# A change to a kernel

A Trainium2 kernel in raw Bass. Each change is traced through the code before it is run; then its result is given, and at the end why.

## The inputs

The reference program's inputs, by name, type and shape:

~~~text
x: float32 [16, 256, 256]
ctx_1024: float32 [16, 256, 256]
mask_BxS2_if1: int32 [16, 256]
L0_attn_w_qkv: float32 [768, 256]
L0_attn_w_proj: float32 [256, 256]
L0_attn_q_norm_w: float32 [16]
L0_attn_k_norm_w: float32 [16]
L0_xattn_Wq: float32 [256, 256]
L0_xattn_Wk: float32 [256, 256]
L0_xattn_Wv: float32 [256, 256]
L0_xattn_Wo: float32 [256, 256]
L0_ffn_routing_token: float32 [256]
L0_ffn_gamma_l: float32 [256]
L0_ffn_w1_l: float32 [128, 256]
L0_ffn_b1_l: float32 [128]
L0_ffn_w2_l: float32 [256, 128]
L0_ffn_b2_l: float32 [256]
L0_ffn_gamma_h: float32 [256]
L0_ffn_w1_h: float32 [1024, 256]
L0_ffn_b1_h: float32 [1024]
L0_ffn_w2_h: float32 [256, 1024]
L0_ffn_b2_h: float32 [256]
~~~

## The kernel

This version passes the check below. Parts that the changes do not touch are left out, as marked.

~~~python
from contextlib import ExitStack
import numpy as np
import concourse.bass as bass
from concourse import mybir
B, T, D, H = 16, 256, 256, 16
HD = D // H
P = 128
TT = T // P
C = D // P
HC = P // HD
TERMS_Q = (0, 0, 0, 1, 1, 2)
TERMS_K = (0, 1, 2, 0, 1, 0)
NPROD = len(TERMS_Q) * HD
ROW_BIAS = NPROD
ROW_MAX = NPROD + 1
K_MAX = ROW_MAX
K_ALL = ROW_MAX + 3
VW = 32
HG = 4
NG = H // HG
FCH = 9
LIGHT = FCH - 1
BIG = -1e30
NORM_EPS, LN_EPS = 1e-6, 1e-5
def build(nc, io):
    f32, bf16, i32 = mybir.dt.float32, mybir.dt.bfloat16, mybir.dt.int32
    f32r = mybir.dt.float32r
    ALU, ACT, AX = mybir.AluOpType, mybir.ActivationFunctionType, mybir.AxisListType
    ctx = ExitStack()
    with ctx:
        def sb(name, shape, dt=f32):
            return ctx.enter_context(nc.sbuf_tensor(name, shape, dt))
        def sem(name):
            return ctx.enter_context(nc.semaphore(name))
        wqk1 = [sb(f"wqk1{part}", [P, C, 2 * D], f32r) for part in ("high", "low")]
        wv1 = [sb(f"wv1{part}", [P, C, D], f32r) for part in ("high", "low")]
        wo1 = sb("wo1", [P, C, D])
        wq2 = sb("wq2", [P, C, D])
        wk2 = [sb(f"wk2{part}", [P, C, D], f32r) for part in ("high", "low")]
        wv2 = [sb(f"wv2{part}", [P, C, D], f32r) for part in ("high", "low")]
        wo2 = sb("wo2", [P, C, D])
        w1h = sb("w1h", [P, C, FCH * P], f32r); w1l = sb("w1l", [P, C, FCH * P], f32r); w2 = sb("w2", [P, FCH, D])
        b1 = sb("b1", [P, FCH]); b2sum = sb("b2sum", [P, D])
        gam = sb("gam", [P, 2, C])
        cs = sb("cs", [P, TT, 2, HD // 2])
        nw = sb("nw", [P, 2, HD])
        ropeC = sb("ropeC", [P, TT, 2, HD]); ropeS = sb("ropeS", [P, TT, 2, HD])
        idf = sb("idf", [P, P]); idb = sb("idb", [P, P], bf16)
        cmask = sb("cmask", [P, 2, P])
        cmaskb = sb("cmaskb", [P, 2, P], bf16)
        maski = sb("maski", [B, T], i32); maskf = sb("maskf", [B, T]); maskb = sb("maskb", [B, T], bf16)
        xT = sb("xT", [P, C, T]); xTp = [sb(f"xT{part}", [P, C, T], f32r) for part in ("high", "low")]
        ctxT = sb("ctxT", [P, C, T]); ctxp = [sb(f"ctx{part}", [P, C, T], f32r) for part in ("high", "low")]
        x1T = sb("x1T", [P, C, T])
        xnh = sb("xnh", [P, C, T], f32r); xnl = sb("xnl", [P, C, T], f32r)
        x0 = sb("x0", [P, TT, D]); x1c = sb("x1c", [P, TT, D])
        y = [None, sb("y1", [P, TT, D]), sb("y2", [P, TT, D]), sb("y3", [P, TT, D])]
        st = [None] + [sb(f"st{a}", [P, TT, 6]) for a in (1, 2, 3)]
        mv = [None] + [sb(f"mv{a}", [P, TT, 2]) for a in (1, 2, 3)]
        rstd = [None] + [sb(f"rstd{a}", [P, TT]) for a in (1, 2, 3)]
        ve = [None] + [sb(f"ve{a}", [P, TT]) for a in (1, 2, 3)]
        xo = [None, sb("x1", [P, TT, D]), sb("x2", [P, TT, D]), sb("x3", [P, TT, D])]
        sq = sb("sq", [P, TT, 2 * D]); ss = sb("ss", [P, TT, 2 * H]); rr = sb("rr", [P, TT, 2 * H]); ms = sb("ms", [P, TT, 2 * H]); nt = sb("nt", [P, TT, 2 * H])
        qn = sb("qn", [P, TT, 2 * D]); rot = sq; qc = sb("qc", [P, TT, 2 * D]); qr = sb("qr", [P, TT, 2 * D])
        xn = sb("xn", [P, TT, D])
        part2 = sb("part2", [P, TT]); ss2 = sb("ss2", [P, TT])
        x2b = sb("x2b", [P, TT, D]); rr2 = sb("rr2", [P, TT]); ssm = sb("ssm", [P, TT])
        warm = sb("warm", [P, 1])
        minus_half = sb("minus_half", [P, TT])
        nat = [None] + [[sb(f"nat{a}{s}", [P, 3, C * T], bf16) for s in "qk"] for a in (1, 2)]
        rest = sb("rest", [P, C * T])
        stk = [None] + [[sb(f"stk{a}{s}", [K_ALL, H, T], bf16) for s in "qk"] for a in (1, 2)]
        va1 = [sb(f"va1{n}", [P, TT, H, VW]) for n in "ab"]; va2 = sb("va2", [P, TT, H, VW])
        mx3 = sb("mx3", [P, H, 3])
        mx2 = sb("mx2", [P, TT, H])
        nm = [None] + [sb(f"nm{a}", [P, TT, H]) for a in (1, 2)]
        nr = [None] + [sb(f"nr{a}", [P, TT, H]) for a in (1, 2)]
        mp = [None] + [sb(f"mp{a}", [P, TT, 3, H], bf16) for a in (1, 2)]
        mT = [None] + [sb(f"mT{a}", [3 * H, T], bf16) for a in (1, 2)]
        pr = sb("pr", [P, 2 * HG, 3 * P])
        oT = sb("oT", [P, NG, T])
        rden = [None] + [sb(f"rden{a}", [P, TT, H]) for a in (1, 2)]
        on = sb("on", [P, TT, D])
        onT = [None] + [sb(f"onT{a}", [P, C, T]) for a in (1, 2)]
        g = sb("g", [P, FCH, T])
        b2 = y[3]
        staged = pr[:, :, :].rearrange("p h t -> p (h t)")
        wqk1raw = staged[:, 0:2 * C * D].rearrange("p (c n) -> p c n", c=C)
        wv1raw = staged[:, 2 * C * D:3 * C * D].rearrange("p (c n) -> p c n", c=C)
        wk2raw, wv2raw = [staged[:, n * C * D:(n + 1) * C * D].rearrange("p (c n) -> p c n", c=C) for n in (3, 4)]
        w1raw = g[:, :, :].rearrange("p j t -> p (j t)").rearrange("p (c n) -> p c n", c=C)
        kb = nc.dram_tensor("kb", [B, T], bf16)
        bank = [ctx.enter_context(nc.psum_tensor(f"bank{i}", [P, 512], f32)) for i in range(8)]
        bankb = [bk[:, :].bitcast(bf16) for bk in bank]
        OT_BANK, FFN_BANK = 3, 4
        QK1_BANK, V_BANK = (4, 7), (None, 5, 7)
        X1T_BANK, XNT_BANK = 6, 7
        MAX_BANK = (None, 3, 7)
        TOK_BANK = (None, (6, 7), (5, 7))
        DIM_BANK = (None, 5, 5)
        PROJ_BANK = (None, 6, 7)
        SPLIT_BANK = (None, (5, 6), (6, 5))
        HIDDEN_BANK = (4, 3)
        def two(name):
            return [None, sem(name + "1"), sem(name + "2")]
        s_xhigh = sem("xT_high_ready"); s_xlow = sem("xT_low_ready"); s_whalf = sem("self_weights_halved"); s_chalf = sem("cross_weights_halved"); s_chigh = sem("ctx_high_ready"); s_clow = sem("ctx_low_ready")
        s_wqk1 = sem("wqk1_loaded"); s_wself = sem("self_weights_loaded"); s_wcross = sem("cross_weights_loaded"); s_wffn = sem("ffn_weights_loaded")
        s_const = sem("consts_ready"); s_mask = sem("keybias_step"); s_rows = sem("fixed_rows_ready")
        s_table = sem("rope_table_step"); s_scaled = sem("ffn_weights_scaled"); s_halved = sem("w1_high_ready"); s_w1 = sem("w1_halves_ready"); s_xnhigh = sem("xn_high_ready")
        s_kb = sem("keybias_stored"); s_pool = sem("pool_step")
        s_xT = sem("xT_loaded"); s_ctxT = sem("ctxT_loaded"); s_x0 = sem("x0_loaded")
        s_qk1 = sem("qk1_ready"); s_sq = sem("squares_ready"); s_ss = sem("dve_ss");
        s_qn = sem("qn_ready"); s_rot = sem("pool_rot"); s_rope = sem("rope_ready")
        s_v = two("v_ready"); s_va = two("va_ready")
        s_nat = two("nat_ready"); s_hi = two("hi_ready"); s_rest = two("dve_rest"); s_mid = two("dve_mid")
        s_split = two("split_ready"); s_stk = two("stack_loaded")
        s_s = two("scores_ready"); s_mx = two("max_ready"); s_nm = two("dve_nm"); s_mp = two("maxparts_ready")
        s_mt = two("maxT_ready"); s_mT = two("maxT_copied"); s_ml = two("max_loaded")
        s_st = two("scoresT_ready"); s_exp = two("exp_ready"); s_prob = two("probs_ready")
# ... lines 120 to 132 left out
        def wait(eng, s, value):
            if isinstance(value, int) and value <= 0:
                return
            eng.wait_ge(s, value)
        def wait_apart(eng, *waits):
            for s, value in waits:
                wait(eng, s, value)
        def tokens(dram, b):
            return dram[bass.ds(b, 1)].rearrange("o (t p) d -> p (o t) d", p=P)
        def dims(dram, b):
            return dram[bass.ds(b, 1)].rearrange("o (c p) t -> p (o c) t", p=P)
        def first(b):
            return isinstance(b, int) and b == 0
        def starting(b):
            return b == 0
        def live(b):
            return not isinstance(b, int) or 0 <= b < B
        def iterations(step):
            for i in range(-2, B + 4):
                step(i)
        turns = [turn for i in range(B + 1) for turn in (("S", 1, i), ("S", 2, i - 1), ("T", 1, i), ("T", 2, i - 1))
                 if 0 <= turn[2] < B]
        RING = (0, 1, 2)
        def ring_bank(kind, a, b, h):
            return bank[RING[(H * turns.index((kind, a, b)) + h) % len(RING)]]
        def wait_ring(eng, kind, a, b, h):
            tile = H * turns.index((kind, a, b)) + h - len(RING)
            if tile >= 0:
                before, a0, b0 = turns[tile // H]
                eng.wait_ge((s_mx if before == "S" else s_exp)[a0], H * b0 + tile % H + 1)
        def values_of(a, b):
            return va1[b % 2] if a == 1 else va2
        h2 = HD // 2
        def rotate(eng, ops, b):
            for t in range(TT):
# ... lines 168 to 173 left out
                for s in range(2):
                    ops.tensor_tensor(qc[:, t, s * D:(s + 1) * D].rearrange("p (h d) -> p h d", d=HD),
                                    qn[:, t, s * D:(s + 1) * D].rearrange("p (h d) -> p h d", d=HD),
                                    ropeC[:, t, s:s + 1, :].to_broadcast([P, H, HD]), ALU.mult)
                    for half in range(2):
                        last = ops.tensor_tensor(rv[:, s, :, half, :], qv[:, s, :, 1 - half, :],
                                               ropeS[:, t, s:s + 1, half * h2:(half + 1) * h2]
                                               .to_broadcast([P, H, h2]), ALU.mult)
                last.then_inc(s_rot, 1)
                eng.wait_ge(s_rot, n + 1)
# ... lines 184 to 192 left out
            def load(dst, src, s):
                sp.dma_start(dst, src).then_inc(s, 16)
# ... lines 195 to 203 left out
            def stack_parts(a, b, nth, s):
                terms = (TERMS_Q, TERMS_K)[s]
                for part, ready in ((0, s_hi[a]), (1, s_mid[a]), (2, s_split[a])):
                    sp.wait_ge(ready, 2 * b + nth + 1)
                    for r in range(len(terms)):
                        if terms[r] == part:
                            load(stk[a][s][r * HD:(r + 1) * HD, :, :], nat[a][s][:, part, :], s_stk[a])
            def stacks(a, b):
                wait(sp, s_st[a], H * b)
                if a == 2:
                    if first(b):
                        sp.wait_ge(s_rows, 5)
                    load(stk[2][1][ROW_BIAS:ROW_BIAS + 1, :, :],
                         kb.ap()[bass.ds(b, 1), :].rearrange("o (h t) -> o h t", h=1).to_broadcast([1, H, T]), s_stk[2])
                for nth, s in enumerate((None, (0, 1), (1, 0))[a]):
                    stack_parts(a, b, nth, s)
            def maxima(a, b):
                sp.wait_ge(s_mT[a], b + 1)
                load(stk[a][0][ROW_MAX:ROW_MAX + 3, :, :], mT[a][:, :], s_ml[a])
# ... lines 223 to 247 left out
        def _(pe):
            def mm(out, lhsT, rhs, start, stop, check=False):
                return nc.tensor.matmul(out, lhsT, rhs, start=start, stop=stop, skip_group_check=check)
            def tok_proj(out, src, t, w, lo, n):
                for c in range(C):
                    last = mm(out, src[:, c, t * P:(t + 1) * P], w[:, c, lo:lo + n], c == 0, c == C - 1)
                return last
            def halves_proj(out, src, t, w):
                products = [(x, y, c) for x, y in ((src[0], w[0]), (src[0], w[1]), (src[1], w[0])) for c in range(C)]
                for n, (x, y, c) in enumerate(products):
                    last = mm(out, x[:, c, t * P:(t + 1) * P], y[:, c, :], n == 0, n == len(products) - 1)
                return last
            def dim_proj(out, w, lo, src):
                for c in range(C):
                    last = mm(out, w[:, c, lo:lo + P], src[:, c, :], c == 0, c == C - 1)
                return last
            def four_transposes(k, src):
                for c in range(C):
                    for t in range(TT):
                        last = nc.tensor.transpose(bank[k][:, c * T + t * P:c * T + (t + 1) * P],
                                                   src[:, t, c * P:(c + 1) * P], idf[:, :])
                return last
            def qk1(b, t):
                pe.wait_ge(s_xlow, b + 1)
                wait(pe, s_qn, TT * b)
                if t == 0 and live(b - 5):
                    pe.wait_ge(s_y[3], b - 4)
                if t == 1 and live(b - 2):
                    pe.wait_ge(s_on[1], TT * (b - 1))
                halves_proj(bank[QK1_BANK[t]][:, :], xTp, t, wqk1).then_inc(s_qk1, 1)
            def v1(b):
                if first(b):
                    pe.wait_ge(s_whalf, 4)
                if live(b - 2):
                    pe.wait_ge(s_onT[1], b - 1)
                elif live(b - 1):
                    pe.wait_ge(s_rest[1], 2 * (b - 1) + 1)
                for t in range(TT):
                    last = halves_proj(bank[V_BANK[1]][:, t * D:(t + 1) * D], xTp, t, wv1)
                last.then_inc(s_v[1], 1)
            def transpose_x1(b):
                pe.wait_ge(s_x[1], TT * (b + 1))
                four_transposes(X1T_BANK, xo[1]).then_inc(s_x1t, 1)
# ... lines 291 to 304 left out
            def v2(b):
                if live(b - 1):
                    pe.wait_ge(s_y[2], b)
                elif live(b + 2):
                    pe.wait_ge(s_qn, TT * (b + 3))
                for t in range(TT):
                    last = halves_proj(bank[V_BANK[2]][:, t * D:(t + 1) * D], ctxp, t, wv2)
                last.then_inc(s_v[2], 1)
            def q2(b):
                pe.wait_ge(s_x1T, b + 1)
                for c in range(C):
                    last = dim_proj(bank[SPLIT_BANK[2][0]][:, c * T:(c + 1) * T], wq2, c * P, x1T)
                last.then_inc(s_nat[2], 1)
            def transpose_xn(b):
                pe.wait_ge(s_xn, TT * (b + 1))
                if live(b + 1):
                    pe.wait_ge(s_mT[2], b + 2)
                four_transposes(XNT_BANK, xn).then_inc(s_xnt, 1)
            def hidden(b, j):
                if j == 0:
                    if first(b):
                        pe.wait_ge(s_w1, 1)
                    pe.wait_ge(s_xnT, b + 1)
                    if live(b + 4):
                        pe.wait_ge(s_qn, TT * (b + 4) + 1)
                    else:
                        wait(pe, s_y[3], b)
                elif j == 1:
                    if live(b + 1):
                        pe.wait_ge(s_oT[2], NG * (b + 2))
                    else:
                        wait(pe, s_g, FCH * b)
                else:
                    pe.wait_ge(s_g, FCH * b + j - 1)
                out = bank[HIDDEN_BANK[j % 2]][:, 0:T]
                products = [(w, x, c) for w, x in ((w1h, xnh), (w1h, xnl), (w1l, xnh)) for c in range(C)]
                for n, (w, x, c) in enumerate(products):
                    last = mm(out, w[:, c, j * P:(j + 1) * P], x[:, c, :], n == 0, n == len(products) - 1)
                last.then_inc(s_h, 1)
            def transpose_qk1(b):
                pe.wait_ge(s_rope, TT * (b + 1))
                if live(b - 3):
                    pe.wait_ge(s_onT[2], b - 2)
                pe.wait_ge(s_va[1], b + 1)
                four_transposes(SPLIT_BANK[1][0], qr[:, :, 0:D]).then_inc(s_nat[1], 1)
                if live(b - 2):
                    pe.wait_ge(s_rest[2], 2 * (b - 1))
                wait(pe, s_rest[1], 2 * b)
                four_transposes(SPLIT_BANK[1][1], qr[:, :, D:2 * D]).then_inc(s_nat[1], 1)
            def scores(a, b, h):
                if h == 0:
                    if first(b):
                        pe.wait_ge(s_rows, (None, 3, 5)[a])
                    pe.wait_ge(s_stk[a], 16 * NSTK[a] * (b + 1))
                wait_ring(pe, "S", a, b, h)
                out = ring_bank("S", a, b, h)
                q, kk = stk[a]
                on_pe = a in MASKED_ON_PE
                if on_pe:
                    blocks = out[:, 0:3 * P].rearrange("p (k t) -> p k t", k=3)
                    mm(blocks[:, 0:3:2, :], idb[:, :], cmaskb[:, :, :], True, False, True)
                mm(out[:, 0:P], q[0:K_MAX, h, 0:P], kk[0:K_MAX, h, 0:P], not on_pe, not on_pe, True)
                mm(out[:, P:3 * P], q[0:K_MAX, h, P:T], kk[0:K_MAX, h, :], not on_pe, True, True)\
                    .then_inc(s_s[a], 1)
            def transpose_max(a, b):
                pe.wait_ge(s_mp[a], b + 1)
                if a == 2:
                    pe.wait_ge(s_va[2], b + 1)
                else:
                    if live(b - 3):
                        pe.wait_ge(s_g, FCH * (b - 3) + LIGHT)
                    if live(b - 2):
                        pe.wait_ge(s_oT[2], NG * (b - 1))
                    wait(pe, s_oT[1], NG * b)
                for t in range(TT):
                    last = nc.tensor.transpose(bankb[MAX_BANK[a]][0:3 * H, t * P:(t + 1) * P], mp[a][:, t, :, :], idb[:, :])
                last.then_inc(s_mt[a], 1)
            def scores_t(a, b, h):
                if h == 0:
                    pe.wait_ge(s_ml[a], 16 * (b + 1))
                wait_ring(pe, "T", a, b, h)
                out = ring_bank("T", a, b, h)
                q, kk = stk[a]
                mm(out[:, 0:T], kk[0:K_ALL, h, 0:P], q[0:K_ALL, h, :], True, True)
                mm(out[:, T:3 * P], kk[0:K_ALL, h, P:T], q[0:K_ALL, h, P:T], True, True).then_inc(s_st[a], 1)
            def values(a, b, gr):
                pe.wait_ge(s_prob[a], H * b + HG * (gr + 1))
                if gr == 0:
                    pe.wait_ge(s_va[a], b + 1)
                    if a == 1:
                        pe.wait_ge(s_mT[1], b + 1)
                    elif live(b + 1):
                        pe.wait_ge(s_oT[1], NG * (b + 2))
                    elif live(b - 2):
                        pe.wait_ge(s_g, FCH * (b - 1))
                else:
                    pe.wait_ge(s_oT[a], NG * b + gr)
                v = values_of(a, b)
                for key in range(2):
                    for j in range(HG):
                        h = HG * gr + j
                        out = bank[OT_BANK][VW * j:VW * (j + 1), :]
                        if key == 0:
                            mm(out[:, 0:T], v[:, 0, h, :], pr[:, h % (2 * HG), 0:T], True, False, True)
                        else:
                            last = mm(out[:, P:T], v[:, 1, h, :], pr[:, h % (2 * HG), T:3 * P], False, True, True)
                last.then_inc(s_pv[a], 1)
            def out_tokens(a, b):
                pe.wait_ge(s_oT[a], NG * (b + 1))
                for t in range(TT):
                    if a == 1 and t == 0:
                        if live(b + 1):
                            pe.wait_ge(s_rest[1], 2 * (b + 2))
                        else:
                            pe.wait_ge(s_rest[2], 2 * b)
                    elif a == 1:
# ... lines 421 to 426 left out
                    elif t == 0:
                        if live(b + 3):
                            pe.wait_ge(s_va[1], b + 4)
                        elif live(b + 1):
                            pe.wait_ge(s_onT[1], b + 2)
                        else:
                            wait(pe, s_onT[2], b)
                    else:
                        if live(b + 3):
                            pe.wait_ge(s_qn, TT * (b + 4))
                        elif live(b + 1):
                            pe.wait_ge(s_on[1], TT * (b + 2))
                        else:
                            wait(pe, s_xnT, b)
                    for gr in range(NG):
# ... lines 442 to 444 left out
            def out_dims(a, b):
                pe.wait_ge(s_on[a], TT * (b + 1))
                if a == 1:
                    pe.wait_ge(s_rest[2], 2 * b + 1)
                four_transposes(DIM_BANK[a], on).then_inc(s_ont[a], 1)
            def out_proj(a, b):
                if first(b):
                    pe.wait_ge(s_wcross, 16 * N_CROSS)
                pe.wait_ge(s_onT[a], b + 1)
                for t in range(TT):
                    last = tok_proj(bank[PROJ_BANK[a]][:, t * D:(t + 1) * D], onT[a], t, (None, wo1, wo2)[a], 0, D)
                last.then_inc(s_o[a], 1)
            def ffn_out(b, t, j):
                if t == 0 and j == 0:
                    pe.wait_ge(s_g, FCH * (b + 1))
                last = mm(bank[FFN_BANK][:, t * D:(t + 1) * D], g[:, j, t * P:(t + 1) * P], w2[:, j, :],
                          j == 0, j == FCH - 1)
                if t == TT - 1 and j == FCH - 1:
                    last.then_inc(s_o[3], 1)
            def phase(heads, others):
                for h in range(H + 1):
                    for other in others.get(h, []):
                        other()
                    if heads and h < H:
                        heads(h)
            def step(i):
                s, c, f, l = i, i - 1, i - 2, i - 3
                others = {}
                def add(at, fn, *args):
                    others.setdefault(at, []).append(lambda: fn(*args))
# ... lines 475 to 484 left out
                if live(l):
                    for j in range(FCH):
                        add(HIDDEN_AT[j], hidden, l, j)
                phase((lambda h: scores(1, s, h)) if live(s) else None, others)
                others = {}
                if live(i + 1):
# ... lines 491 to 495 left out
                if live(l):
                    for j in range(FCH):
                        add(FFN0_AT[j], ffn_out, l, 0, j)
                phase((lambda h: scores(2, c, h)) if live(c) else None, others)
                others = {}
                if live(c):
# ... lines 502 to 507 left out
                if live(s):
                    for gr in range(NG - 1):
                        add(HG * gr + VALUES_AFTER, values, 1, s, gr)
                phase((lambda h: scores_t(1, s, h)) if live(s) else None, others)
                others = {}
                if live(s):
# ... lines 514 to 526 left out
                if live(c):
                    for gr in range(NG - 1):
                        add(HG * gr + VALUES_AFTER, values, 2, c, gr)
                phase((lambda h: scores_t(2, c, h)) if live(c) else None, others)
            pe.wait_ge(s_whalf, 2)
            pe.wait_ge(s_const, 1)
            iterations(step)
        @block.scalar
        def _(act):
            def copy(out, in_):
                return nc.scalar.activation(out, in_, ACT.Copy)
            def copy_v(a, b):
                act.wait_ge(s_v[a], b + 1)
                wait(act, s_pv[a], NG * (b - 1) if a == 1 else NG * b)
                copy(values_of(a, b)[:, :, :, 0:HD], bank[V_BANK[a]][:, :].rearrange("p (t h d) -> p t h d", t=TT, h=H))\
                    .then_inc(s_va[a], 1)
            def copy_dims(dst, k):
                return copy(dst[:, :, :], bank[k][:, :].rearrange("p (c t) -> p c t", c=C))
            def copy_out(a, b):
                act.wait_ge(s_ont[a], b + 1)
                wait(act, s_o[a], b)
                copy_dims(onT[a], DIM_BANK[a]).then_inc(s_onT[a], 1)
            def copy_group(a, b, gr):
                act.wait_ge(s_pv[a], NG * b + gr + 1)
                wait(act, s_ott[a], TT * b)
                if a == 1:
                    wait(act, s_ott[2], TT * (b - 1))
                else:
                    wait(act, s_ott[1], TT * (b + 2) if live(b + 1) else TT * B)
                copy(oT[:, gr, :], bank[OT_BANK][:, 0:T]).then_inc(s_oT[a], 1)
            def copy_x1(b):
                act.wait_ge(s_x1t, b + 1)
                wait(act, s_nat[2], 2 * b)
                copy_dims(x1T, X1T_BANK).then_inc(s_x1T, 1)
            def copy_xn(b):
                act.wait_ge(s_xnt, b + 1)
                wait(act, s_h, FCH * b)
                copy_dims(xnh, XNT_BANK).then_inc(s_xnhigh, 1)
            def high_ctx(b):
                act.wait_ge(s_ctxT, 16 * (b + 1))
                wait(act, s_v[2], b)
                copy(ctxp[0][:, :, :], ctxT[:, :, :]).then_inc(s_chigh, 1)
            def high_x(b):
                act.wait_ge(s_xT, 16 * (b + 1))
                wait(act, s_v[1], b)
                copy(xTp[0][:, :, :], xT[:, :, :]).then_inc(s_xhigh, 1)
            def exponential(a, b, h):
# ... lines 574 to 579 left out
                elif live(b + 1):
                    act.wait_ge(s_pv[1], NG * (b + 1) + 3 + h // HG)
                else:
                    act.wait_ge(s_pv[2], NG * (b - 1) + 3 + h // HG)
                nc.scalar.activation(pr[:, h % (2 * HG), :], ring_bank("T", a, b, h)[:, 0:3 * P], ACT.Exp, scale=HD ** -0.5)\
                    .then_inc(s_exp[a], 1)
            def gelu(b, j):
                act.wait_ge(s_h, FCH * b + j + 1)
                if j == 0:
                    if first(b):
                        act.wait_ge(s_wffn, 16 * N_FFN)
                        act.wait_ge(s_w1, 1)
                    wait(act, s_o[3], b)
                nc.scalar.activation(g[:, j, :], bank[HIDDEN_BANK[j % 2]][:, 0:T], ACT.Gelu, bias=b1[:, j:j + 1])\
                    .then_inc(s_g, 1)
            def load_ffn():
                load(w1raw[:, :, 0:LIGHT * P], io["w1h"].rearrange(chunks, p=P), s_wffn)
                load(w1raw[:, :, LIGHT * P:FCH * P], io["w1l"].rearrange(chunks, p=P), s_wffn)
                load(w2[:, 0:LIGHT, :], io["w2h"].rearrange(chunks, p=P), s_wffn)
                load(w2[:, LIGHT, :], io["w2l"], s_wffn)
                load(b1[:, 0:LIGHT], io["b1h"], s_wffn)
                load(b1[:, LIGHT:FCH], io["b1l"], s_wffn)
                load(gam[:, :, :], io["gam"], s_wffn)
                load(b2[:, :, :], io["b2"].rearrange("(o s) d -> o s d", o=1).to_broadcast([P, 2, D]), s_wffn)
# ... lines 604 to 658 left out
            def squares(b, t):
                act.wait_ge(s_qk1, TT * b + t + 1)
                wait(act, s_ss, TT * b)
                wait(act, s_rope, TT * b)
                nc.scalar.activation(sq[:, t, :], bank[QK1_BANK[t]][:, :], ACT.Square).then_inc(s_sq, 1)
            def high_part(a, b, s, nth):
                act.wait_ge(s_nat[a], 2 * b + nth + 1)
                wait(act, s_stk[a], 16 * NSTK[a] * b)
                copy(nat[a][s][:, 0, :], bank[SPLIT_BANK[a][s]][:, :]).then_inc(s_hi[a], 1)
            def load(dst, src, s):
                act.dma_start(dst, src).then_inc(s, 16)
            chunks = "(c p) n -> p c n"
            for w, name in ((wk2raw, "wk2"), (wv2raw, "wv2"), (wo1, "wo1"), (wq2, "wq2"), (wo2, "wo2")):
                load(w[:, :, :], io[name].rearrange(chunks, p=P), s_wcross)
            act.wait_ge(s_const, 1)
            iterations(step)
        @block.vector
        def _(dve):
            V = nc.vector
            def take_rest(a, b, s, nth):
                dve.wait_ge(s_hi[a], 2 * b + nth + 1)
                n = nat[a][s]
                if nth == 1:
                    dve.wait_ge(s_split[a], 2 * b + 1)
                elif a == 1:
                    wait(dve, s_split[2], 2 * (b - 1))
                elif live(b + 1):
                    dve.wait_ge(s_split[1], 2 * (b + 2))
                else:
                    dve.wait_ge(s_split[2], 2 * b)
                V.tensor_tensor(rest[:, :], bank[SPLIT_BANK[a][s]][:, :], n[:, 0, :], ALU.subtract)\
                    .then_inc(s_rest[a], 1)
            def split_rest(a, b, s, nth):
                n = nat[a][s]
                dve.wait_ge(s_rest[a], 2 * b + nth + 1)
                V.tensor_copy(n[:, 1, :], rest[:, :]).then_inc(s_mid[a], 1)
                dve.wait_ge(s_mid[a], 2 * b + nth + 1)
                V.tensor_tensor(n[:, 2, :], rest[:, :], n[:, 1, :], ALU.subtract).then_inc(s_split[a], 1)
            def split(a, b, s, nth):
                take_rest(a, b, s, nth)
                split_rest(a, b, s, nth)
            cm = cmask[:, :, :].rearrange("p k t -> p (k t)")
            def maxima(a, b, between):
                for h in range(H):
                    if h in between:
                        between[h]()
                    scored = ring_bank("S", a, b, h)
                    dve.wait_ge(s_s[a], H * b + h + 1)
                    if a in MASKED_ON_PE:
                        V.tensor_reduce(mx3[:, h, :], scored[:, 0:3 * P].rearrange("p (k t) -> p k t", k=3),
                                        AX.X, ALU.max, negate=True).then_inc(s_mx[a], 1)
                        continue
                    for t, lo, hi in ((0, 0, P), (1, P, 3 * P)):
                        masked = scored[:, lo:hi]
                        last = V.tensor_tensor_reduce(out=masked, in0=masked, in1=cm[:, 2 * P - (hi - lo):2 * P],
                                                      scale=1.0, scalar=-3e38, op0=ALU.add, op1=ALU.max,
                                                      accum_out=mx2[:, t, h:h + 1])
                    last.then_inc(s_mx[a], 1)
            def max_parts(a, b):
                dve.wait_ge(s_mx[a], H * (b + 1))
                if a in MASKED_ON_PE:
                    V.tensor_copy(nm[a][:, 0, :], mx3[:, :, 0])
                    V.tensor_tensor(nm[a][:, 1, :], mx3[:, :, 1], mx3[:, :, 2], ALU.min).then_inc(s_nm[a], 1)
                else:
                    V.tensor_scalar(nm[a][:, :, :], mx2[:, :, :], -1.0, None, ALU.mult).then_inc(s_nm[a], 1)
                dve.wait_ge(s_nm[a], 4 * b + 1)
                wait(dve, s_mt[a], b)
                V.tensor_copy(mp[a][:, :, 0, :], nm[a][:, :, :]).then_inc(s_nm[a], 1)
                dve.wait_ge(s_nm[a], 4 * b + 2)
                V.tensor_tensor(nr[a][:, :, :], nm[a][:, :, :], mp[a][:, :, 0, :], ALU.subtract).then_inc(s_nm[a], 1)
                dve.wait_ge(s_nm[a], 4 * b + 3)
                V.tensor_copy(mp[a][:, :, 1, :], nr[a][:, :, :]).then_inc(s_nm[a], 1)
                dve.wait_ge(s_nm[a], 4 * b + 4)
                V.tensor_tensor(mp[a][:, :, 2, :], nr[a][:, :, :], mp[a][:, :, 1, :], ALU.subtract).then_inc(s_mp[a], 1)
            def max_t(a, b):
                dve.wait_ge(s_mt[a], b + 1)
                wait(dve, s_ml[a], 16 * b)
                V.tensor_copy(mT[a][:, :], bankb[MAX_BANK[a]][0:3 * H, 0:T]).then_inc(s_mT[a], 1)
            def normalise_heads(a, b):
                for t in range(TT):
                    dve.wait_ge(s_ott[a], TT * b + t + 1)
                    o = bank[TOK_BANK[a][t]][:, :].rearrange("p (h w) -> p h w", w=VW)
                    V.reciprocal(rden[a][:, t, :], o[:, :, HD]).then_inc(s_rd[a], 1)
                    dve.wait_ge(s_rd[a], TT * b + t + 1)
                    wait(dve, s_ont[a], b)
                    if a == 1:
                        wait(dve, s_ont[2], b - 1)
                    else:
                        wait(dve, s_ont[1], b + 2 if live(b + 1) else B)
                    V.tensor_tensor(on[:, t, :].rearrange("p (h d) -> p h d", d=HD), o[:, :, 0:HD],
                                    rden[a][:, t, :].rearrange("p (h o) -> p h o", o=1).to_broadcast([P, H, HD]),
                                    ALU.mult).then_inc(s_on[a], 1)
            def add_residual(a, b, k, resid):
                dve.wait_ge(s_o[a], b + 1)
                wait(dve, s_x[a], TT * b)
                V.tensor_tensor(y[a][:, :, :], bank[k][:, :].rearrange("p (t d) -> p t d", t=TT), resid[:, :, :], ALU.add)\
                    .then_inc(s_y[a], 1)
            def statistics(a, b):
                dve.wait_ge(s_y[a], b + 1)
                for t in range(TT):
                    V.bn_stats(st[a][:, t, :], y[a][:, t, :]).then_inc(s_bn[a], 1)
                for t in range(TT):
                    dve.wait_ge(s_bn[a], TT * b + t + 1)
                    V.bn_aggr(mv[a][:, t, :], st[a][:, t, :]).then_inc(s_mv[a], 1)
                dve.wait_ge(s_mv[a], TT * (b + 1))
                wait(dve, s_rs[a], b)
                V.tensor_scalar(ve[a][:, :], mv[a][:, :, 1], LN_EPS, None, ALU.add).then_inc(s_ve[a], 1)
            def layer_norm(a, b):
                dve.wait_ge(s_rs[a], b + 1)
                if a == 1:
                    wait(dve, s_x1t, b)
                    wait(dve, s_x1c, b)
                elif a == 2:
                    wait(dve, s_x2b, b)
                else:
                    wait(dve, s_out, 16 * b)
                for t in range(TT):
                    V.tensor_scalar(xo[a][:, t, :], y[a][:, t, :], mv[a][:, t, 0:1], rstd[a][:, t:t + 1],
                                    ALU.subtract, ALU.mult).then_inc(s_x[a], 1)
            def norm2(b):
                V.tensor_tensor(part2[:, :], mv[2][:, :, 1], rstd[2][:, :], ALU.mult).then_inc(s_p2, 1)
                dve.wait_ge(s_p2, b + 1)
                V.scalar_tensor_tensor(out=ss2[:, :], in0=part2[:, :], scalar=float(D), in1=rstd[2][:, :],
                                       op0=ALU.mult, op1=ALU.mult).then_inc(s_ss2, 1)
                dve.wait_ge(s_ss2, b + 1)
                wait(dve, s_sc2, b)
                V.tensor_scalar(ssm[:, :], ss2[:, :], 1e-24, None, ALU.max).then_inc(s_ssm, 1)
            def scale2(b):
                dve.wait_ge(s_sc2, b + 1)
                wait(dve, s_xnt, b)
                dve.wait_ge(s_x[2], TT * (b + 1))
                for t in range(TT):
                    V.tensor_scalar(xn[:, t, :], xo[2][:, t, :], rr2[:, t:t + 1], None, ALU.mult).then_inc(s_xn, 1)
            def roots_qk(b):
                for t in range(TT):
# ... lines 794 to 797 left out
                n = NEWTON * b
                V.tensor_scalar(ms[:, :, :], ss[:, :, :], 1.0 / HD, NORM_EPS, ALU.mult, ALU.add).then_inc(s_new, 1)
                dve.wait_ge(s_new, n + 1)
                V.tensor_scalar(nt[:, :, :].bitcast(i32), ms[:, :, :].bitcast(i32), 1, None, ALU.logical_shift_right)\
                    .then_inc(s_new, 1)
                dve.wait_ge(s_new, n + 2)
                V.tensor_scalar(rr[:, :, :].bitcast(i32), nt[:, :, :].bitcast(i32), -1.0, float(0x5F3759DF),
                                ALU.mult, ALU.add).then_inc(s_new, 1)
            def newton(b, k):
                n = NEWTON * b + 3 * k
                dve.wait_ge(s_new, n + 3)
                V.tensor_tensor(nt[:, :, :], rr[:, :, :], rr[:, :, :], ALU.mult).then_inc(s_new, 1)
                dve.wait_ge(s_new, n + 4)
                V.scalar_tensor_tensor(out=nt[:, :, :], in0=ms[:, :, :], scalar=-0.5, in1=nt[:, :, :],
                                       op0=ALU.mult, op1=ALU.mult).then_inc(s_new, 1)
                dve.wait_ge(s_new, n + 5)
                V.scalar_tensor_tensor(out=rr[:, :, :], in0=nt[:, :, :], scalar=1.5, in1=rr[:, :, :],
                                       op0=ALU.add, op1=ALU.mult).then_inc(s_new, 1)
            def scale_qk(b, t):
                dve.wait_ge(s_new, NEWTON * (b + 1))
                wait(dve, s_rope, TT * b)
                V.tensor_tensor(qn[:, t, :].rearrange("p (h d) -> p h d", d=HD),
                                bank[QK1_BANK[t]][:, :].rearrange("p (h d) -> p h d", d=HD),
                                rr[:, t, :].rearrange("p (h o) -> p h o", o=1).to_broadcast([P, 2 * H, HD]),
                                ALU.mult).then_inc(s_qn, 1)
            def scale_w1():
                dve.wait_ge(s_wffn, 16 * N_FFN)
                for c in range(C):
                    for which, lo, hi in ((0, 0, LIGHT * P), (1, LIGHT * P, FCH * P)):
                        w = w1raw[:, c, lo:hi]
                        V.tensor_scalar(w, w, gam[:, which, c:c + 1], float(D) ** 0.5, ALU.mult, ALU.mult)\
                            .then_inc(s_scaled, 1)
                V.tensor_tensor(b2sum[:, :], b2[:, 0, :], b2[:, 1, :], ALU.add).then_inc(s_scaled, 1)
                dve.wait_ge(s_scaled, N_SCALED)
                V.tensor_copy(w1h[:, :, :], w1raw).then_inc(s_halved, 1)
                dve.wait_ge(s_halved, 1)
                V.tensor_tensor(w1l[:, :, :], w1raw, w1h[:, :, :].bitcast(f32), ALU.subtract).then_inc(s_w1, 1)
            def low_xn(b):
                dve.wait_ge(s_xnhigh, b + 1)
                wait(dve, s_h, FCH * b)
                V.tensor_tensor(xnl[:, :, :], bank[XNT_BANK][:, :].rearrange("p (c t) -> p c t", c=C),
                                xnh[:, :, :].bitcast(f32), ALU.subtract).then_inc(s_xnT, 1)
            def step(i):
                s, c, f, l = i, i - 1, i - 2, i - 3
                def scaled(t):
                    if live(i + 1):
                        scale_qk(i + 1, t)
                def normalise_cross():
                    if live(f):
                        normalise_heads(2, f)
                def split_cross_q():
                    if live(c):
                        split(2, c, 0, 1)
                if live(s):
                    maxima(1, s, {QN_AT[0]: lambda: scaled(0), QN_AT[1]: lambda: scaled(1),
                                  NORM2_AT: normalise_cross, SPLITQ_AT: split_cross_q})
                    max_parts(1, s)
                else:
                    scaled(0)
                    scaled(1)
# ... lines 858 to 861 left out
                def residual_cross():
                    if live(f):
                        dve.wait_ge(s_x1c, f + 1)
                        add_residual(2, f, PROJ_BANK[2], x1c)
                def max_rows():
                    if live(s):
                        max_t(1, s)
                def statistics_cross():
                    if live(f):
                        statistics(2, f)
                if live(c):
                    maxima(2, c, {RESID2_AT: residual_cross, MAXT_AT: max_rows, STAT2_AT: statistics_cross})
                    max_parts(2, c)
                else:
                    residual_cross()
                    max_rows()
# ... lines 878 to 894 left out
                    dve.wait_ge(s_x2b, l + 1)
                    add_residual(3, l, FFN_BANK, x2b)
                    statistics(3, l)
                if live(s):
                    take_rest(2, s, 1, 0)
                    normalise_heads(1, s)
                    split_rest(2, s, 1, 0)
                if live(l):
                    layer_norm(3, l)
                if live(i + 2):
                    roots_qk(i + 2)
                if live(s):
                    dve.wait_ge(s_x0, 16 * (s + 1))
                    add_residual(1, s, PROJ_BANK[1], x0)
                    statistics(1, s)
                if live(i + 2):
                    newton(i + 2, 0)
                if live(s):
                    layer_norm(1, s)
                if live(i + 2):
                    newton(i + 2, 1)
                    newton(i + 2, 2)
                if first(i + 1):
                    halve_cross()
                    more_rows()
            two_ones = float(np.array([0x3F803F80], np.uint32).view(np.float32)[0])
            def rows(a, s, lo, hi, value):
                V.memset(stk[a][s][lo:hi, :, :].bitcast(f32), value).then_inc(s_rows, 1)
            def more_rows():
                rows(2, 1, ROW_BIAS, K_ALL, two_ones)
                rows(2, 0, ROW_BIAS, ROW_BIAS + 1, two_ones)
            rows(1, 1, ROW_BIAS, K_ALL, two_ones)
            rows(1, 0, ROW_BIAS, ROW_BIAS + 1, two_ones)
            def halves(raw, parts, count):
                V.tensor_copy(parts[0][:, :, :], raw).then_inc(s_whalf, 1)
                dve.wait_ge(s_whalf, count + 1)
                V.tensor_tensor(parts[1][:, :, :], raw, parts[0][:, :, :].bitcast(f32), ALU.subtract).then_inc(s_whalf, 1)
            def halve_cross():
                dve.wait_ge(s_wcross, 16 * N_CROSS)
                for n, (w, raw) in enumerate(((wk2, wk2raw), (wv2, wv2raw))):
                    V.tensor_copy(w[0][:, :, :], raw).then_inc(s_chalf, 1)
                    dve.wait_ge(s_chalf, 2 * n + 1)
                    V.tensor_tensor(w[1][:, :, :], raw, w[0][:, :, :].bitcast(f32), ALU.subtract).then_inc(s_chalf, 1)
            dve.wait_ge(s_wqk1, 16)
            halves(wqk1raw, wqk1, 0)
            dve.wait_ge(s_rows, 2)
            rows(1, 1, ROW_BIAS, ROW_BIAS + 1, 0.0)
            dve.wait_ge(s_kb, 16)
            V.tensor_copy(maskf[:, :], maski[:, :]).then_inc(s_mask, 1)
            dve.wait_ge(s_mask, 1)
            V.tensor_scalar(maskf[:, :], maskf[:, :], 0.0, None, ALU.is_equal).then_inc(s_mask, 1)
            dve.wait_ge(s_mask, 2)
            V.tensor_scalar(maskb[:, :], maskf[:, :], BIG, None, ALU.mult).then_inc(s_mask, 1)
            dve.wait_ge(s_wself, 16 * N_SELF)
            halves(wv1raw, wv1, 2)
            for t in range(TT):
                for s in range(2):
                    for half in range(2):
                        d = slice(half * h2, (half + 1) * h2)
                        V.tensor_tensor(ropeC[:, t, s, d], cs[:, t, 0, :], nw[:, s, d], ALU.mult).then_inc(s_table, 1)
                    V.scalar_tensor_tensor(out=ropeS[:, t, s, 0:h2], in0=cs[:, t, 1, :], scalar=-1.0,
                                           in1=nw[:, s, h2:HD], op0=ALU.mult, op1=ALU.mult).then_inc(s_table, 1)
                    V.tensor_tensor(ropeS[:, t, s, h2:HD], cs[:, t, 1, :], nw[:, s, 0:h2], ALU.mult).then_inc(s_table, 1)
            iterations(step)
        @block.gpsimd
        def _(pool):
            G = nc.gpsimd
            def power(out, base, done, ready, b):
                pool.wait_ge(ready, b + 1)
                w = out.shape[-1]
                G.tensor_tensor(out, base, minus_half[:, 0:w], ALU.pow)\
                    .then_inc(done, 1)
            def mask_probs(a, b, between):
                for h in range(H):
                    if h in between:
                        between[h]()
                    wait_apart(pool, (s_exp[a], H * b + h + 1))
                    slot = pr[:, h % (2 * HG), :].rearrange("p (k t) -> p k t", t=P)[:, 0:3:2, :]
                    G.affine_select(out=slot, in_=slot, compare_op=ALU.is_ge, fill=0.0, base=0,
                                    pattern=[[0, 2], [1, P]], channel_multiplier=-1).then_inc(s_prob[a], 1)
            def step(i):
                s, c, f, l = i, i - 1, i - 2, i - 3
                if first(i):
                    pool.wait_ge(s_table, TT * 2 * 4)
                if live(i + 1) and not starting(i + 1):
                    rotate(pool, G, i + 1)
                if live(l):
# ... lines 982 to 997 left out
                        .then_inc(s_clow, 1)
                if live(c):
                    pool.wait_ge(s_x[1], TT * (c + 1))
                    wait(pool, s_y[2], c)
                    G.tensor_copy(x1c[:, :, :], xo[1][:, :, :]).then_inc(s_x1c, 1)
                if live(f):
                    power(rstd[2][:, :], ve[2][:, :], s_rs[2], s_ve[2], f)
                roots = {}
                if live(f):
                    roots[RR2_AT] = lambda: power(rr2[:, :], ssm[:, :], s_sc2, s_ssm, f)
                if live(s):
                    mask_probs(1, s, roots)
                else:
                    for h in sorted(roots):
                        roots[h]()
                roots = {}
                if live(l):
                    roots[RSTD3_AT] = lambda: power(rstd[3][:, :], ve[3][:, :], s_rs[3], s_ve[3], l)
                if live(s):
                    roots[RSTD1_AT] = lambda: power(rstd[1][:, :], ve[1][:, :], s_rs[1], s_ve[1], s)
                if live(c):
                    mask_probs(2, c, roots)
                else:
                    for h in sorted(roots):
                        roots[h]()
            for m in (idf, idb):
                G.memset(m[:, :], 0.0).then_inc(s_pool, 1)
            G.memset(minus_half[:, :], -0.5)
            G.memset(cmaskb[:, :, :], 0.0)
            G.memset(cmask[:, :, :], 0.0).then_inc(s_pool, 1)
            for v in (*va1, va2):
                G.memset(v[:, :, :, :], 0.0).then_inc(s_pool, 1)
            pool.wait_ge(s_pool, 6)
            for m in (idf, idb):
                G.affine_select(out=m[:, :], in_=m[:, :], compare_op=ALU.not_equal, fill=1.0, base=0,
                                pattern=[[-1, P]], channel_multiplier=1)
            for diag, n in ((cmask[:, 1, :], 1), (cmaskb[:, :, :], 2)):
                G.affine_select(out=diag, in_=diag, compare_op=ALU.is_ge, fill=BIG, base=0,
                                pattern=[[0, 2], [-1, P]][2 - n:], channel_multiplier=1)
            for v in (*va1, va2):
                last = G.memset(v[:, :, :, HD:HD + 1], 1.0)
            last.then_inc(s_const, 1)
            iterations(step)
MASKED_ON_PE = (1, 2)
VALUES_AFTER = 7
X1T_AT, OUT2_AT, Q2_AT = 1, (3, 5, 10, 12), 4
HIDDEN_AT = (6, 6, 8, 8, 11, 11, 14, 14, 16)
QKT_AT, MAX1_AT, V2_AT = 2, 4, 6
FFN0_AT = (3, 5, 7, 8, 9, 10, 11, 12, 13)
MAX2_AT, XNT_AT = 5, 12
FFN1_AT = (0, 1, 2, 3, 4, 6, 8, 9, 10)
K2_AT, OUT1_AT, QK1_AT, V1_AT = 1, (3, 4, 8, 10), (3, 9), 13
COPY2_AT, COPY_XN_AT, COPY_V1_AT = 4, 13, 15
COPY1_AT, SQ_AT = (0, 3, 3, 9), (5, 10)
QN_AT, NORM2_AT, SPLITQ_AT, RESID2_AT, MAXT_AT, STAT2_AT = (1, 2), 5, 6, 1, 3, 6
RR2_AT, RSTD3_AT, RSTD1_AT = 5, 3, 13
NSTK = (None, 2 * len(TERMS_Q), 2 * len(TERMS_Q) + 1)
NEWTON = 3 + 3 * 3
N_SELF, N_CROSS, N_FFN = 3, 5, 8
N_SCALED = 2 * C + 1
def kernel(**inputs):
    import numpy as _np
    import concourse.bacc as _bacc
    from concourse import mybir as _mybir
    from concourse.bass_utils import run_bass_kernel_spmd as _run
    a = {k: _np.asarray(v) for k, v in inputs.items()}
    half = HD // 2
    freqs = _np.float32(32.0) ** (-_np.arange(0, HD, 2, dtype=_np.float32) / _np.float32(HD))
    angle = _np.arange(T, dtype=_np.float32)[:, None] * freqs[None, :].astype(_np.float32)
    def by_pairs(w):
        return w.reshape(D, HC, C, HD).transpose(0, 2, 3, 1).reshape(D, D)
    arrays = {
        "x": a["x"], "xT": a["x"].transpose(0, 2, 1), "ctxT": a["ctx_1024"].transpose(0, 2, 1),
        "mask": a["mask_BxS2_if1"],
        "wqk1": a["L0_attn_w_qkv"][:2 * D].T, "wv1": a["L0_attn_w_qkv"][2 * D:].T, "wo1": a["L0_attn_w_proj"].T,
        "wq2": by_pairs(a["L0_xattn_Wq"]), "wk2": by_pairs(a["L0_xattn_Wk"]), "wv2": a["L0_xattn_Wv"], "wo2": a["L0_xattn_Wo"],
        "w1h": a["L0_ffn_w1_h"].T, "w1l": a["L0_ffn_w1_l"].T, "w2h": a["L0_ffn_w2_h"].T, "w2l": a["L0_ffn_w2_l"].T,
        "b1h": a["L0_ffn_b1_h"].reshape(FCH - 1, P).T, "b1l": a["L0_ffn_b1_l"].reshape(1, P).T,
        "gam": _np.stack([a["L0_ffn_gamma_h"].reshape(C, P), a["L0_ffn_gamma_l"].reshape(C, P)]).transpose(2, 0, 1),
        "b2": _np.stack([a["L0_ffn_b2_h"], a["L0_ffn_b2_l"]]),
        "nw": _np.stack([a["L0_attn_q_norm_w"], a["L0_attn_k_norm_w"]]),
        "cossin": _np.concatenate([_np.cos(angle), _np.sin(angle)], axis=1).astype(_np.float32),
    }
    nc = _bacc.Bacc("TRN2", target_bir_lowering=False, num_devices=1)
    feed, io = {}, {}
    for name, value in arrays.items():
        value = _np.ascontiguousarray(value)
        feed[f"in_{name}"] = value
        io[name] = nc.dram_tensor(f"in_{name}", value.shape, _mybir.dt.from_np(value.dtype), kind="ExternalInput").ap()
    io["out"] = nc.dram_tensor("out_x", (B, T, D), _mybir.dt.float32, kind="ExternalOutput").ap()
# ... lines 1088 to 1091 left out
~~~

## The check

Each version is built for the chip and then run in the instruction-level simulator with its race detector on. The run must end, and the outputs must be finite and agree with the reference within bounds. A version can fail by a data race, a semaphore race, a deadlock, NaN or inf, wrong values, a read of memory that it has not written, or a refusal by the build. The simulator fills memory that was never written with NaN and refuses most reads of bytes that still belong to an earlier tile. The race detector takes semaphore waits and drains, with what follows from them, as order. Queue order serves between TensorE's matmuls and transposes, except in the row-tile case below; on another engine it does not order a compute instruction's write after an earlier compute instruction's read, whatever the distance. It also counts as data races, when nothing orders them, two engines on one PSUM bank and 32-partition quadrant, reads included; two matmuls from different row tiles of one tiling mode into one bank and quadrant; and two Pool instructions in which different Q7 cores both read or both write the same 16 partitions, the cores being counted from each operand's start partition. A wait on an engine's compute instruction covers its earlier compute instructions. Most reads of SBUF or PSUM bytes last written under another tensor's name are refused, padding included.

## Change 1, to the kernel above

~~~diff
--- before.py
+++ after.py
@@ -72,7 +72,7 @@
         stk = [None] + [[sb(f"stk{a}{s}", [K_ALL, H, T], bf16) for s in "qk"] for a in (1, 2)]
         va1 = [sb(f"va1{n}", [P, TT, H, VW]) for n in "ab"]; va2 = sb("va2", [P, TT, H, VW])
         mx3 = sb("mx3", [P, H, 3])
-        mx2 = sb("mx2", [P, TT, H])
+        mx2 = sb("mx2", [P, 3, TT])
         nm = [None] + [sb(f"nm{a}", [P, TT, H]) for a in (1, 2)]
         nr = [None] + [sb(f"nr{a}", [P, TT, H]) for a in (1, 2)]
         mp = [None] + [sb(f"mp{a}", [P, TT, 3, H], bf16) for a in (1, 2)]
@@ -359,7 +359,7 @@
                 wait_ring(pe, "S", a, b, h)
                 out = ring_bank("S", a, b, h)
                 q, kk = stk[a]
-                on_pe = a in MASKED_ON_PE
+                on_pe = h not in MASKED_ON_DVE[a]
                 if on_pe:
                     blocks = out[:, 0:3 * P].rearrange("p (k t) -> p k t", k=3)
                     mm(blocks[:, 0:3:2, :], idb[:, :], cmaskb[:, :, :], True, False, True)
@@ -704,23 +704,23 @@
                         between[h]()
                     scored = ring_bank("S", a, b, h)
                     dve.wait_ge(s_s[a], H * b + h + 1)
-                    if a in MASKED_ON_PE:
+                    if h not in MASKED_ON_DVE[a]:
                         V.tensor_reduce(mx3[:, h, :], scored[:, 0:3 * P].rearrange("p (k t) -> p k t", k=3),
                                         AX.X, ALU.max, negate=True).then_inc(s_mx[a], 1)
                         continue
+                    n = MASKED_ON_DVE[a].index(h)
                     for t, lo, hi in ((0, 0, P), (1, P, 3 * P)):
                         masked = scored[:, lo:hi]
                         last = V.tensor_tensor_reduce(out=masked, in0=masked, in1=cm[:, 2 * P - (hi - lo):2 * P],
-                                                      scale=1.0, scalar=-3e38, op0=ALU.add, op1=ALU.max,
-                                                      accum_out=mx2[:, t, h:h + 1])
+                                                      scale=-1.0, scalar=3e38, op0=ALU.add, op1=ALU.min,
+                                                      accum_out=mx2[:, n, t:t + 1])
                     last.then_inc(s_mx[a], 1)
             def max_parts(a, b):
                 dve.wait_ge(s_mx[a], H * (b + 1))
-                if a in MASKED_ON_PE:
-                    V.tensor_copy(nm[a][:, 0, :], mx3[:, :, 0])
-                    V.tensor_tensor(nm[a][:, 1, :], mx3[:, :, 1], mx3[:, :, 2], ALU.min).then_inc(s_nm[a], 1)
-                else:
-                    V.tensor_scalar(nm[a][:, :, :], mx2[:, :, :], -1.0, None, ALU.mult).then_inc(s_nm[a], 1)
+                V.tensor_copy(nm[a][:, 0, :], mx3[:, :, 0])
+                V.tensor_tensor(nm[a][:, 1, :], mx3[:, :, 1], mx3[:, :, 2], ALU.min)
+                lo, hi, skip = MASKED_ON_DVE[a][0], MASKED_ON_DVE[a][-1] + 1, MASKED_ON_DVE[a][1] - MASKED_ON_DVE[a][0]
+                V.tensor_copy(nm[a][:, :, lo:hi:skip].rearrange("p t n -> p n t"), mx2[:, :, :]).then_inc(s_nm[a], 1)
                 dve.wait_ge(s_nm[a], 4 * b + 1)
                 wait(dve, s_mt[a], b)
                 V.tensor_copy(mp[a][:, :, 0, :], nm[a][:, :, :]).then_inc(s_nm[a], 1)
@@ -935,6 +935,7 @@
                     V.tensor_copy(w[0][:, :, :], raw).then_inc(s_chalf, 1)
                     dve.wait_ge(s_chalf, 2 * n + 1)
                     V.tensor_tensor(w[1][:, :, :], raw, w[0][:, :, :].bitcast(f32), ALU.subtract).then_inc(s_chalf, 1)
+            V.memset(mx3[:, :, :], 0.0)
             dve.wait_ge(s_wqk1, 16)
             halves(wqk1raw, wqk1, 0)
             dve.wait_ge(s_rows, 2)
@@ -1038,7 +1039,7 @@
                 last = G.memset(v[:, :, :, HD:HD + 1], 1.0)
             last.then_inc(s_const, 1)
             iterations(step)
-MASKED_ON_PE = (1, 2)
+MASKED_ON_DVE = (None, (11, 12, 13), (9, 11, 13))
 VALUES_AFTER = 7
 X1T_AT, OUT2_AT, Q2_AT = 1, (3, 5, 10, 12), 4
 HIDDEN_AT = (6, 6, 8, 8, 11, 11, 14, 14, 16)
~~~

### Trace

**Step 1. The hunks.**
- `mx2` changes from `[P, TT, H]` to `[P, 3, TT]`.
- `scores`: `on_pe = h not in MASKED_ON_DVE[a]` picks the mask path per head, on ring banks 0 to 2.
- `maxima`: the branch is per head. `n` is the head's place in the tuple. The reduce gets `scale=-1.0`, `scalar=3e38` and `ALU.min`, and writes `mx2[:, n, t:t + 1]`.
- `max_parts`: two writes of `nm[a]` from `mx3` come first, then a strided copy from `mx2` that carries the `s_nm` increment.
- `V.memset(mx3, 0.0)` is added in the DVE start-up work, before `dve.wait_ge(s_wqk1, 16)`.
- `MASKED_ON_DVE = (None, (11, 12, 13), (9, 11, 13))` replaces `MASKED_ON_PE`.

**Step 2. Shapes.** `mx2` shrinks from 32 to 6 floats per partition, so space is no concern. For a=1, lo=11, hi=14, skip=1 gives heads 11, 12, 13. For a=2, lo=9, hi=14, skip=2 gives 9, 11, 13. The destination is P by 2 by 3, rearranged to P by 3 by 2, which equals `mx2[:, :, :]`. Partitions stay in dim 0. Index `n` runs 0, 1, 2 in the same order as the slice. These agree.

**Step 3. Scores without the mask matmul.** For head 11 of a=1, the first matmul writes columns 0:128 with start True and the second writes 128:384 with start True. Does the second start damage the first result? The Trainium skill's PSUM page says that `first_mm` clears the bits and not the data, and nothing accumulates on 0:128 afterwards. The data survives. For head 10 the mask matmul starts, blocks 0 and 2 accumulate, and block 1 has a clear bit and is overwritten. Switching paths between heads on one ring bank is harmless, since each head's first matmul has start True.

**Step 4. The DVE mask operand.** `cm` is `cmask`, whose block 0 is zero and block 1 causal. t=0 uses `cm[:, 128:256]`, the causal block. t=1 uses `cm[:, 0:256]`, zero and then causal. Widths are 128 and 256, matching the scores. Who orders the Pool writes of `cmask` before this read? They precede the memset that increments `s_const`. PE waits for `s_const` at 1, and DVE waits for `s_s`, incremented by a later PE matmul. The chain holds.

**Step 5. Banks and ring.** DVE now rewrites a ring bank in place. Its wait is `dve.wait_ge(s_s[a], H * b + h + 1)`, with the increment on the head's last matmul. PE returns three tiles later through `wait_ring`, which waits for `s_mx` at that head's count. That increment sits on the second reduce, and a wait on it covers the first. The two reduces touch disjoint columns and different elements of `mx2`. One input is in PSUM and one in SBUF, with a 4-byte output into PSUM, which the access rules allow. Each head still gives one `s_mx` increment, so 16 per batch is kept.

**Step 6. Sign.** Is min of the scaled value the negative of the masked maximum? If the scale acts on the sum, the element is -(score + mask): masked ones become about +1e30 and min ignores them, giving -max, which matches `negate=True` of the other path. If the scale acted on in0 alone, masked elements would be -1e30 and win the min. The printed scale of 1.0 did not distinguish the two, and the Trainium skill does not say. This remains a smaller risk to the values.

**Step 7. The mx3 memset.** Heads 11 to 13 of `mx3` are not written by a=1 in the first batch, yet `mx3[:, :, 0]` reads all 16. The memset supplies zeros. It has no increment, but the later DVE `tensor_copy` in `halves` increments `s_whalf`, and `dve.wait_ge(s_whalf, count + 1)` follows, so the memset is complete before any reduce. Later, stale finite values from the other attention sit there (head 12 from a=2, head 9 from a=1). They are meant to be replaced.

**Step 8. The three writes of nm.** At a=1, b=0, after `dve.wait_ge(s_mx[a], H * (b + 1))`, that is 16, the DVE queue holds:
1. `V.tensor_copy(nm[a][:, 0, :], mx3[:, :, 0])`, writing t=0, heads 0 to 15.
2. `V.tensor_tensor(nm[a][:, 1, :], ..., ALU.min)`, writing t=1, heads 0 to 15.
3. `V.tensor_copy(nm[a][:, :, lo:hi:skip]..., mx2)`, writing heads 11, 12, 13 in both t rows.

Does anything order write 3 after writes 1 and 2? In floats of `nm1`, write 1 covers 0 to 15, write 2 covers 16 to 31, and write 3 covers 11 to 13 and 27 to 29. The overlap is real. Writes 1 and 2 carry no increment, and no wait stands between the three. The first wait is `dve.wait_ge(s_nm[a], 4 * b + 1)`, after write 3. The check counts semaphore waits and drains as order and grants queue order only to TensorE. The Trainium skill's VectorE page likewise warns that the pipeline flush between DVE instructions is not a data-visibility fence. The same engine's start-up code places `dve.wait_ge(s_rows, 2)` between the two memsets that both write `stk[1][1]` row `ROW_BIAS`. Here the equivalent is missing.

The old code's unsynchronised pair wrote disjoint rows of `nm`, so it had no such overlap. For a=2 the same happens at floats 9, 11, 13 and 25, 27, 29. All 16 batches repeat it on every schedule.

**Step 9. The remaining reuse.** `s_nm` still rises by 4 less the `s_mp` step as before: one from write 3 and one from each of the next three, so counts 4b+1 to 4b+4 match. The wait at 4b+1 covers the reads of `mx3` and `mx2`, so the next `maxima` writes follow them. The rewrite of `nm[a]` one batch later follows its last reader, which incremented `s_nm` to 4b+3 and was waited for. No cycle of waits is added. The omitted parts of `step` do not bear on the three adjacent lines.

**Step 10. Weighing.** The certain finding is the unordered overlapping pair of DVE writes to `nm[a]`, met at the first `max_parts(1, 0)`. The meaning of `scale` is only a possible fault and would show later, in the outputs. Deadlock, NaN and unwritten reads closed. The forecast is that the race detector reports a data race on `nm1`. The doubt left is whether the detector also holds write after write on one in-order engine to a semaphore.

Verdict before the run: it fails with a data race (chance of passing: 17 in 100).

### Result

The version failed with a data race.

~~~text
RaceCondition: Single-core race (core 0)
WRITE(nm1) without proper synchronization with prior op WRITE(nm1) which is DVE instruction #113, but this WRITE is only synchronized with DVE instructions through #112.
Prior Instruction I-12659 : DVE TensorCopy wait:S[max_ready1]>=16 out=[dt.float32@nm1_set:[[32, 128], [1, 16]]] in=[dt.float32@mx3_set:[[48, 128], [3, 16]]] 
Current Instruction I-12661 : DVE TensorCopy out=[dt.float32@nm1_set+11:[[32, 128], [1, 3], [16, 2]]] in=[dt.float32@mx2_set:[[6, 128], [1, 6]]]  update:S[dve_nm1]++1
~~~

## Why change 1 failed

Another version passed the same check. Against the failing version:

~~~diff
--- before.py
+++ after.py
@@ -71,8 +71,7 @@
         rest = sb("rest", [P, C * T])
         stk = [None] + [[sb(f"stk{a}{s}", [K_ALL, H, T], bf16) for s in "qk"] for a in (1, 2)]
         va1 = [sb(f"va1{n}", [P, TT, H, VW]) for n in "ab"]; va2 = sb("va2", [P, TT, H, VW])
-        mx3 = sb("mx3", [P, H, 3])
-        mx2 = sb("mx2", [P, 3, TT])
+        mx3 = [None] + [sb(f"mx3{a}", [P, H, 3]) for a in (1, 2)]
         nm = [None] + [sb(f"nm{a}", [P, TT, H]) for a in (1, 2)]
         nr = [None] + [sb(f"nr{a}", [P, TT, H]) for a in (1, 2)]
         mp = [None] + [sb(f"mp{a}", [P, TT, 3, H], bf16) for a in (1, 2)]
@@ -705,22 +704,19 @@
                     scored = ring_bank("S", a, b, h)
                     dve.wait_ge(s_s[a], H * b + h + 1)
                     if h not in MASKED_ON_DVE[a]:
-                        V.tensor_reduce(mx3[:, h, :], scored[:, 0:3 * P].rearrange("p (k t) -> p k t", k=3),
+                        V.tensor_reduce(mx3[a][:, h, :], scored[:, 0:3 * P].rearrange("p (k t) -> p k t", k=3),
                                         AX.X, ALU.max, negate=True).then_inc(s_mx[a], 1)
                         continue
-                    n = MASKED_ON_DVE[a].index(h)
                     for t, lo, hi in ((0, 0, P), (1, P, 3 * P)):
                         masked = scored[:, lo:hi]
                         last = V.tensor_tensor_reduce(out=masked, in0=masked, in1=cm[:, 2 * P - (hi - lo):2 * P],
                                                       scale=-1.0, scalar=3e38, op0=ALU.add, op1=ALU.min,
-                                                      accum_out=mx2[:, n, t:t + 1])
+                                                      accum_out=mx3[a][:, h, t:t + 1])
                     last.then_inc(s_mx[a], 1)
             def max_parts(a, b):
                 dve.wait_ge(s_mx[a], H * (b + 1))
-                V.tensor_copy(nm[a][:, 0, :], mx3[:, :, 0])
-                V.tensor_tensor(nm[a][:, 1, :], mx3[:, :, 1], mx3[:, :, 2], ALU.min)
-                lo, hi, skip = MASKED_ON_DVE[a][0], MASKED_ON_DVE[a][-1] + 1, MASKED_ON_DVE[a][1] - MASKED_ON_DVE[a][0]
-                V.tensor_copy(nm[a][:, :, lo:hi:skip].rearrange("p t n -> p n t"), mx2[:, :, :]).then_inc(s_nm[a], 1)
+                V.tensor_copy(nm[a][:, 0, :], mx3[a][:, :, 0])
+                V.tensor_tensor(nm[a][:, 1, :], mx3[a][:, :, 1], mx3[a][:, :, 2], ALU.min).then_inc(s_nm[a], 1)
                 dve.wait_ge(s_nm[a], 4 * b + 1)
                 wait(dve, s_mt[a], b)
                 V.tensor_copy(mp[a][:, :, 0, :], nm[a][:, :, :]).then_inc(s_nm[a], 1)
@@ -935,7 +931,8 @@
                     V.tensor_copy(w[0][:, :, :], raw).then_inc(s_chalf, 1)
                     dve.wait_ge(s_chalf, 2 * n + 1)
                     V.tensor_tensor(w[1][:, :, :], raw, w[0][:, :, :].bitcast(f32), ALU.subtract).then_inc(s_chalf, 1)
-            V.memset(mx3[:, :, :], 0.0)
+            for a in (1, 2):
+                V.memset(mx3[a][:, :, :], 3e38)
             dve.wait_ge(s_wqk1, 16)
             halves(wqk1raw, wqk1, 0)
             dve.wait_ge(s_rows, 2)
~~~

In `max_parts(1, 0)` three DVE instructions follow `dve.wait_ge(s_mx[a], H * (b + 1))`, which is 16. `V.tensor_copy(nm[a][:, 0, :], mx3[:, :, 0])` writes floats 0 to 15 of `nm1`; this is I-12659. The `ALU.min` instruction writes 16 to 31. The strided copy from `mx2` is I-12661. It starts at +11 with `[1, 3], [16, 2]` and writes 11, 12, 13 and 27, 28, 29. Only that copy increments `s_nm`, and no wait stands between it and the two writes before it. Its order therefore reaches DVE #112, while the first write is #113. The deciding rule is in the message and the check's text: DVE queue order is not synchronization.

The message names the overlap at 11 to 13. The one with the `ALU.min` write, at 27 to 29, is likely a race too, but is not reported.

The repair's second hunk sends `accum_out` to `mx3[a][:, h, t:t + 1]` and deletes the strided copy, so each float of `nm` is written once. Separate `mx3` tensors and the 3e38 fill keep column 2 neutral in the min. This cures the overlap.

Chip harm is unclear. The VectorE page denies that the DRAIN makes a same-engine read-after-write safe, and says one intervening DVE op removed that staleness. It gives nothing on write after write. Not run on a chip.

The trace in hindsight. Step 8 decided it, with the right three writes, the right floats and the missing wait; the message confirms the pair I-12659 and I-12661. The result settles step 10's doubt whether the detector holds write after write on one DVE queue to a semaphore: it does. Step 6 left a guess open, whether `scale=-1.0` acts on the sum. The passing version keeps that line and gives right values, so in the simulator the doubt is closed; for the chip it is not run. The second fault feared there is thus not present in the simulator. No deciding step rested on left-out lines.

To carry over. When a change patches some elements of a DVE result with a second DVE write, compute both footprints and look for a semaphore wait between them. An unsynchronised pair that was clean because its rows were disjoint gives no cover to a third write across those rows.
